# A change to a kernel

A Trainium2 kernel in raw Bass. Each change is traced through the code before it is run; then its result is given, and at the end why.

## The inputs

The reference program's inputs, by name, type and shape:

~~~text
x: float32 [32, 128, 128]
ctx_768: float32 [32, 128, 96]
L0_xattn_ln1_g: float32 [128]
L0_xattn_ln1_b: float32 [128]
L0_xattn_Wq1: float32 [128, 1024]
L0_xattn_Wk1: float32 [128, 1024]
L0_xattn_Wv1: float32 [128, 1024]
L0_xattn_Wo1: float32 [1024, 128]
L0_xattn_bo1: float32 [128]
L0_xattn_ln2_g: float32 [128]
L0_xattn_ln2_b: float32 [128]
L0_xattn_Wq2: float32 [128, 1024]
L0_xattn_Wk2: float32 [96, 1024]
L0_xattn_Wv2: float32 [96, 1024]
L0_xattn_Wo2: float32 [1024, 128]
L0_xattn_bo2: float32 [128]
L0_xattn_ln3_g: float32 [128]
L0_xattn_ln3_b: float32 [128]
L0_xattn_Wp: float32 [128, 1024]
L0_xattn_bp: float32 [1024]
L0_xattn_Wf2: float32 [512, 128]
L0_xattn_bf2: float32 [128]
L1_xattn_Wq: float32 [128, 128]
L1_xattn_bq: float32 [128]
L1_xattn_Wk: float32 [96, 128]
L1_xattn_bk: float32 [128]
L1_xattn_Wv: float32 [96, 128]
L1_xattn_bv: float32 [128]
L1_xattn_Wo: float32 [128, 128]
L1_xattn_bo: float32 [128]
L1_xattn_ln_g: float32 [128]
L1_xattn_ln_b: float32 [128]
L1_xattn_W1: float32 [128, 512]
L1_xattn_b1: float32 [512]
L1_xattn_W2: float32 [512, 128]
L1_xattn_b2: float32 [128]
L2_xattn_Wq: float32 [128, 1024]
L2_xattn_Wk: float32 [96, 1024]
L2_xattn_Wv: float32 [96, 1024]
L2_xattn_Wo: float32 [1024, 128]
L2_xattn_bo: float32 [128]
L2_xattn_gamma: float32 [128]
L2_xattn_beta: float32 [128]
L3_xattn_Wq: float32 [128, 128]
L3_xattn_Wk: float32 [128, 96]
L3_xattn_Wv: float32 [128, 96]
L3_xattn_Wo: float32 [128, 128]
L3_xattn_bo: float32 [128]
~~~

## The kernel

This version passes the check below. Parts that the changes do not touch are left out, as marked.

~~~python
from contextlib import ExitStack
from dataclasses import dataclass
import concourse.bass as bass
from concourse import mybir
FP32 = mybir.dt.float32
ALU = mybir.AluOpType
ACT = mybir.ActivationFunctionType
AX = mybir.AxisListType
BATCHES, TOKENS, DIM = 32, 128, 128
CTX = 96
HEADS = 16
WIDE = 64
# ... lines 13 to 15 left out
FF_HIDDEN = 4 * DIM
BANK = 512
START_COUNT = 10
SLOT_HEADS = 8
# ... lines 20 to 39 left out
    def plus(self, k):
        return At(self.n + k, self.i)
    def times(self, per, k=0):
        if self.i is None:
            return per * self.n + k
        return self.i * per + (per * self.n + k)
# ... lines 46 to 48 left out
class Ring:
# ... lines 50 to 55 left out
        for _, _, engine in order:
            self.per_step[engine] += 1
        self.engine = {name: engine for fills in (order, *other_orders.values()) for name, _, engine in fills}
# ... lines 59 to 68 left out
    def bank(self, name, at):
        return self.fill[name, at.n] % self.BANKS
    def before(self, name, at):
# ... lines 72 to 74 left out
        engine, base = self.at_fill[n]
        return engine, (base if at.i is None else at.i * self.per_step[engine] + base)
def pipeline(engine, step, first, last, steady_first, steady_last, before_loop=lambda: None):
# ... lines 78 to 88 left out
    for _ in range(count):
        nc.tensor.matmul(to, ident[:, :], ident[:, :], start=True, stop=True)
def build(nc, a, out):
    ctx = ExitStack()
    with ctx:
        def sb(name, shape):
            return ctx.enter_context(nc.sbuf_tensor(name, shape, FP32))
        def sem(name):
            return ctx.enter_context(nc.semaphore(name))
        x = sb("x", [TOKENS, BATCHES, DIM])
        ctxT = sb("ctxT", [CTX + 1, BATCHES, TOKENS])
        ident = sb("ident", [128, 128])
        ones_row = CTX
        W = {}
# ... lines 103 to 110 left out
            W["L3", w + "T"] = sb(f"L3_w{w}T", [128, DIM])
        bq = sb("bq", [128, 1])
        head_mask = sb("head_mask", [128, SLOT_HEADS])
        quad_mask = sb("quad_mask", [128, 4])
        wp = sb("wp", [DIM, 2 * FF_HIDDEN])
        wf2 = sb("wf2", [128, 4, DIM])
        w1 = sb("w1", [DIM, FF_HIDDEN])
        w2 = sb("w2", [128, 4, DIM])
        bp = sb("bp", [128, 8])
        b1 = sb("b1", [128, 4])
        norm = {n: (sb(f"{n}_g", [DIM, 1]), sb(f"{n}_b", [DIM, 1])) for n in ("ln1", "ln2", "ln3", "L1_ln", "L2_ln")}
        bias = {n: sb(f"bias_{n}", [128, DIM]) for n in ("L0a", "L0b", "L0ff", "L1", "L1ff", "L2", "L3")}
# ... lines 123 to 127 left out
        early = BATCHES // 4
        groups = ("x_first", "x_early", "x", "ctx", "ln1", "L0a_qk_0", "L0a_qk_1", "L0a", "L0b", "L0ff", "L1", "L2", "L3")
        loaded = {g: sem(f"loaded_{g}") for g in groups}
        stored = sem("stored")
        loads = dict.fromkeys(loaded, 0)
        def load(queue, group, dst, src):
            loads[group] += 16
            queue.dma_start(dst, src).then_inc(loaded[group], 16)
        def column(v):
            return v.rearrange("(p a) -> p a", a=1)
        x_dram = a["x"].rearrange("b p d -> p b d")
        out_dram = out.rearrange("b p d -> p b d")
        def load_norm(queue, group, norm_name, g, b):
            load(queue, group, norm[norm_name][0][:, :], column(a[g]))
            load(queue, group, norm[norm_name][1][:, :], column(a[b]))
        def load_wide(queue, group, layer, suffix, ctx_rows):
# ... lines 144 to 148 left out
        with nc.Block() as block:
            @block.sync
            def _(sp):
                load(sp, "x_first", x[:, 0:2, :], x_dram[:, 0:2, :])
                for w in ("q", "k"):
                    load(sp, "L0a_qk_0", W["L0a", w][:, 0:BANK], a[f"L0_xattn_W{w}1"][:, 0:BANK])
                load_norm(sp, "ln1", "ln1", "L0_xattn_ln1_g", "L0_xattn_ln1_b")
            @block.gpsimd
            def _(pool):
                nc.gpsimd.memset(ident[:, :], 0.0).then_inc(consts_ready, 1)
                pool.wait_ge(consts_ready, 1)
                nc.gpsimd.affine_select(out=ident[:, :], in_=ident[:, :], compare_op=ALU.not_equal, fill=1.0,
                                        base=0, pattern=[[-1, 128]], channel_multiplier=1).then_inc(consts_ready, 1)
# ... lines 162 to 202 stand in the diff
            pool.wait_ge(ones_row_ready, part + 1)
        def set_masks(pool):
            nc.gpsimd.memset(head_mask[:, :], 1.0).then_inc(mask_ready, 1)
            steps = 1
# ... lines 207 to 219 left out
        with nc.sbuf_tensor("ctx_rows", [TOKENS, BATCHES, CTX], FP32) as ctx_rows:
            with nc.allow_non_contiguous_dma(reason="a few hundred bias elements, once"):
                first = Layer("L0a", W["L0a", "q"], W["L0a", "k"], W["L0a", "v"], W["L0a", "o"], bias["L0a"],
# ... lines 223 to 238 left out
        feed_forward(nc, "L0ff", x, x, wp, wf2, bp, bias["L0ff"], norm["ln3"], ident, minus_half, eps, gated=True,
                     waits=[(loaded["L0ff"], loads["L0ff"])])
        with nc.sbuf_tensor("y", [TOKENS, BATCHES, DIM], FP32) as y:
# ... lines 242 to 244 left out
            feed_forward(nc, "L1ff", x, y, w1, w2, b1, bias["L1ff"], norm["L1_ln"], ident, minus_half, eps, gated=False,
                         waits=[(loaded["L1"], loads["L1"])])
# ... lines 247 to 250 left out
        wide_and_narrow(nc, wide, narrow, x, ctxT, ident, minus_half, eps, quad_mask,
                        [(loaded["L2"], loads["L2"]), (loaded["L3"], loads["L3"])], (out_dram, stored))
@dataclass
class Setup:
    ctx_rows: object
    ctx_loaded: tuple
    weights: list
    weights_loaded: tuple
# ... lines 259 to 267 stand in the diff
    loop_steps = BATCHES - 8
# ... lines 269 to 275 stand in the diff
    half_rows = 64
    GROUP = 4
    PAIR = 2 * TOKENS
    def here(at, lag):
        return 0 <= at.n + lag < items
    def layer_of(at):
        return layers[at.n // BATCHES]
# ... lines 283 to 286 left out
    with ExitStack() as ctx:
        def sb(tile, shape):
            return ctx.enter_context(nc.sbuf_tensor(f"{name}_{tile}", shape, FP32))
        def sem(signal):
            return ctx.enter_context(nc.semaphore(f"{name}_{signal}"))
        rows_h = sb("rows_h", [TOKENS, DIM])
        hT = sb("hT", [DIM, 2, 2, TOKENS])
        cT = sb("cT", [CTX, 2, 2, TOKENS])
        qT = [sb("qT_0", [128, 2, GROUP, 2, TOKENS]), sb("qT_1", [128, 1, GROUP, 2, TOKENS])]
        kT = [sb("kT_0", [128, 2, GROUP, 2, TOKENS]), sb("kT_1", [128, 1, GROUP, 2, TOKENS])]
# ... lines 297 to 303 stand in the diff
        table_loader = sb("table_loader", [TOKENS, 1])
        moments = sb("moments", [TOKENS, 2, 2])
        var_eps = sb("var_eps", [TOKENS, 2, 1])
        rstd = sb("rstd", [TOKENS, 2, 1])
        row_max = sb("row_max", [TOKENS, 2, SLOT_HEADS])
        neg_max = sb("neg_max", [TOKENS, SLOT_HEADS])
# ... lines 310 to 314 left out
        emptied = {"act": sem("ring_emptied_act"), "dve": sem("ring_emptied_dve")}
# ... lines 316 to 321 left out
        max_ready = [sem("max_ready_0"), sem("max_ready_1")]
        neg_max_ready = sem("neg_max_ready")
        shifted = sem("shifted")
        exp_ready = [sem("exp_ready_0"), sem("exp_ready_1")]
# ... lines 326 to 331 stand in the diff
            return at.times(1, k + contexts_before[at.n // BATCHES] - BATCHES * (at.n // BATCHES))
        def bank(fill, at):
            return ring_banks[:, ring.bank(fill, at), :]
        def await_filled(engine, fill, at):
            engine.wait_ge(filled[ring.engine[fill]], ring.count(fill, at))
        def await_emptied(engine, fill, at):
            engine.wait_ge(emptied[ring.engine[fill]], ring.count(fill, at))
        def await_all(engine, ready):
            for semaphore, value in ready:
                engine.wait_ge(semaphore, value)
        def steps(engine, step, before_loop=lambda n: None):
            t = first
            for n, start in enumerate(loop_starts):
# ... lines 345 to 347 left out
                with engine.Fori(0, loop_steps // TURN) as turn:
                    i = turn * TURN
                    for k in range(TURN):
                        step(At(start + k, i))
                t = start + loop_steps
            for t in range(t, last + 1):
                step(At(t))
        def slot_probs(at, s):
# ... lines 356 to 362 stand in the diff
            def start_fill(fill, at):
                before = ring.before(fill, at)
                if before:
                    pe.wait_ge(emptied[before[0]], before[1])
                return bank(fill, at)
            def filled_by(instruction, fill):
                instruction.then_inc(filled[ring.engine[fill]], 1)
            def score(at, s):
                halves = at.plus(s - at.n % 2)
                await_emptied(pe, "qb", halves)
                await_emptied(pe, "kb", halves)
# ... lines 374 to 379 left out
                for i in range(GROUP):
                    for r in range(2):
                        part = slice(half_rows * r, half_rows * (r + 1))
# ... lines 383 to 397 stand in the diff
                for m in range(2):
                    last = nc.tensor.matmul(to[:, PAIR * m:PAIR * (m + 1)], w[0:src_rows, 128 * (c + m):128 * (c + m + 1)],
                                            src, start=True, stop=True)
                filled_by(last, fill)
            def kv_pair(at):
                layer = layer_of(at)
                tile = cT if layer.from_context else hT
                return tile[0:layer.kv_rows, at.n // 2 % 2, :, :]
            def queries_keys(at, n):
                layer = layer_of(at)
                if n == 0:
                    if at.n % BATCHES < 2 and at.i is None:
                        await_all(pe, layer.qk_loaded[at.n % BATCHES])
                    if at.n % 2 == 0:
                        await_emptied(pe, "hT", at.plus(1))
# ... lines 413 to 418 left out
            def values(at, n):
                layer = layer_of(at)
                if n == 0 and starts_layer(at):
                    await_all(pe, layer.rest_loaded)
                to = start_fill(f"v{n}", at)
                filled_by(nc.tensor.matmul(to[:, :], kv_pair(at)[:, at.n % 2, :],
                                           layer.wv[0:layer.kv_rows, BANK * n:BANK * (n + 1)],
# ... lines 426 to 439 stand in the diff
                pe.wait_ge(rows_h_ready, at.times(1, 1))
                filled_by(nc.tensor.transpose(start_fill("hT", at)[:, 0:TOKENS], rows_h[:, :], ident[:, :]), "hT")
            def project_out(at):
                await_emptied(pe, "PV0", at)
                to = start_fill("Wo", at)
                for c in range(chunks):
                    if c == GROUP:
                        await_emptied(pe, "PV1", at)
# ... lines 448 to 450 left out
            def turn_context(at, n):
# ... lines 452 to 454 left out
                for k in range(4):
                    last = nc.tensor.transpose(to[0:CTX, TOKENS * k:TOKENS * (k + 1)], setup.ctx_rows[:, 4 * n + k, :],
                                               ident[:, :])
                filled_by(last, f"ctx{n}")
            def turn_weights(at):
                await_all(pe, setup.weights_loaded)
                to = start_fill("weights", at)
                for n, (stored, _, cols) in enumerate(setup.weights):
                    last = nc.tensor.transpose(to[0:cols, DIM * n:DIM * (n + 1)], stored[:, 0:cols], ident[:, :])
                filled_by(last, "weights")
# ... lines 465 to 493 stand in the diff
            steps(pe, step)
        @block.scalar
        def _(act):
            nc.scalar.activation(table_loader[:, :], eps[:, :], ACT.Exp)
            def copied(to, src):
                nc.scalar.activation(to, src, ACT.Copy).then_inc(emptied["act"], 1)
            def exponentiate_0(at, r):
                if r == 0:
# ... lines 502 to 507 stand in the diff
                                                scale=layer_of(at).scale, bias=neg_max[:, n:n + 1],
                                                accum_out=sums[:, r, 0, i:i + 1])
                done.then_inc(exp_ready[0], 1)
            def exponentiate_1(at):
                act.wait_ge(shifted, at.times(1, 1))
                nc.scalar.activation(slot_probs(at, 1), slot_probs(at, 1), ACT.Exp,
                                     scale=layer_of(at).scale).then_inc(exp_ready[1], 1)
            def projections(at, n):
                for fill, tiles in (("qa" if n == 0 else "qb", qT), ("ka" if n == 0 else "kb", kT)):
# ... lines 517 to 547 stand in the diff
            def statistics(at):
                p = at.n % 2
                if at.n in x_loaded and at.i is None:
                    dve.wait_ge(*x_loaded[at.n])
# ... lines 552 to 555 left out
            def normalise(at):
# ... lines 557 to 559 left out
                if at.n >= 1:
                    await_filled(dve, "hT", at.plus(-1))
# ... lines 562 to 565 left out
            def row_maxima(at, s):
                dve.wait_ge(scores_full[s], at.times(1, 1))
                nc.vector.tensor_reduce(row_max[:, s, :], slot(s), AX.X, ALU.max).then_inc(max_ready[s], 1)
                dve.wait_ge(max_ready[s], at.times(1, 1))
            def negate_maxima(at):
                if at.n >= 1:
                    dve.wait_ge(exp_ready[0], at.times(2, 0))
                nc.vector.tensor_scalar(neg_max[:, :], row_max[:, 0, :], -layer_of(at).scale, None,
                                        ALU.mult).then_inc(neg_max_ready, 1)
            def subtract_maxima(at):
                nc.vector.tensor_tensor(slot_probs(at, 1), slot(1),
                                        row_max[:, 1, :].unsqueeze(2).to_broadcast([TOKENS, SLOT_HEADS, TOKENS]),
                                        ALU.subtract).then_inc(shifted, 1)
            def add_up(at):
                dve.wait_ge(exp_ready[1], at.times(1, 1))
                nc.vector.tensor_reduce(sums[:, :, 1, :], slot_probs(at, 1).rearrange("p (r i) k -> p r i k", r=2),
                                        AX.X, ALU.add).then_inc(sum_ready, 1)
            def invert(at, s):
                if s == 0:
                    dve.wait_ge(exp_ready[0], at.times(2, 2))
                else:
                    dve.wait_ge(sum_ready, at.times(1, 1))
# ... lines 588 to 602 stand in the diff
                if starts_layer(at):
                    await_all(dve, layer_of(at).norm_loaded)
                nc.vector.tensor_scalar(hT[:, at.n // 2 % 2, at.n % 2, :], bank("hT", at)[:, 0:TOKENS],
                                        norm[0][:, :], norm[1][:, :], ALU.mult, ALU.add).then_inc(emptied["dve"], 1)
            def finish(at):
                await_filled(dve, "Wo", at)
                dve.wait_ge(x_bias_ready, at.times(1, 1))
                nc.vector.tensor_tensor(x[:, batch(at), :], bank("Wo", at)[:, 0:DIM], x_bias[:, at.n % 2, :],
                                        ALU.add).then_inc(emptied["dve"], 1)
            def turned_weights(at):
                await_filled(dve, "weights", at)
                for n, (_, turned, cols) in enumerate(setup.weights):
# ... lines 615 to 647 stand in the diff
            steps(dve, step, before_loop)
        @block.gpsimd
        def _(pool):
            def inverse_deviation(at):
# ... lines 652 to 659 left out
            def add_bias(at):
                if starts_layer(at):
                    await_all(pool, layer_of(at).rest_loaded)
                if at.n >= 2:
                    await_emptied(pool, "Wo", at.plus(-2))
                nc.gpsimd.tensor_tensor(x_bias[:, at.n % 2, :], x[:, batch(at), :], layer_of(at).bias[:, :],
                                        ALU.add).then_inc(x_bias_ready, 1)
            def stage_context(at):
                if at.i is None and batch(at) % 4 == 0:
                    n = batch(at) // 4
                    await_emptied(pool, f"ctx{n}", At(min(t for t in turns if n in turns[t])))
                if contexts_before[at.n // BATCHES] + at.n % BATCHES >= 4 or at.i is not None:
                    await_filled(pool, "v1", at.plus(-4))
                nc.gpsimd.tensor_copy(cT[:, at.n // 2 % 2, at.n % 2, :], ctxT[0:CTX, batch(at), :]).then_inc(cT_ready, 1)
            def divide(at, s):
                pool.wait_ge(inverted[s], at.times(1, 1))
                to = slot_probs(at, s).rearrange("p (r i) k -> p r i k", r=2)
# ... lines 677 to 699 stand in the diff
            def before_loop(n):
                if n == 1:
                    await_emptied(pool, "ctx7", At(max(turns)))
            steps(pool, step, before_loop)
def narrow_attention(nc, N, x, dst, ctxT, ident, head_mask, waits):
    order = [("T0", 0, "act"), ("T1", 0, "act"), ("Wo", -1, "dve"), ("T2", 0, "act"), ("T3", 0, "act"),
             ("qk", 2, "act"), ("v", 1, "dve"), ("hT", 3, "dve"), ("sum", 0, "dve"), ("PV", 0, "dve")]
    first, last = -3, BATCHES
    steady_first, steady_last = 3, BATCHES - 4
    ring = Ring(order, range(first, last + 1), BATCHES, {})
    GROUP = 4
    QUAD = DIM // 4
    SKEW = QUAD + NARROW
    def here(at, lag):
        return 0 <= at.n + lag < BATCHES
    with ExitStack() as ctx:
        def sb(name, shape):
            return ctx.enter_context(nc.sbuf_tensor(f"{N.name}_{name}", shape, FP32))
        def sem(name):
            return ctx.enter_context(nc.semaphore(f"{N.name}_{name}"))
        rows_h = sb("rows_h", [TOKENS, DIM])
        hT = sb("hT", [DIM, 2, TOKENS])
# ... lines 722 to 728 left out
        oT = sb("oT", [128, TOKENS])
        probs = sb("probs", [TOKENS, 2, 2, SLOT_HEADS, TOKENS])
        probsT = sb("probsT", [TOKENS, HEADS, TOKENS])
# ... lines 732 to 737 left out
        emptied = {"act": sem("ring_emptied_act"), "dve": sem("ring_emptied_dve")}
# ... lines 739 to 748 left out
        block = ctx.enter_context(nc.Block())
        def bank(name, at):
            return ring_banks[:, ring.bank(name, at), :]
        def await_filled(engine, name, at):
            engine.wait_ge(filled[ring.engine[name]], ring.count(name, at))
        def await_emptied(engine, name, at):
            engine.wait_ge(emptied[ring.engine[name]], ring.count(name, at))
# ... lines 756 to 760 left out
        def _(pe):
# ... lines 762 to 764 left out
            def start_fill(name, at):
                before = ring.before(name, at)
                if before:
                    pe.wait_ge(emptied[before[0]], before[1])
                return bank(name, at)
            def filled_by(instruction, name):
                instruction.then_inc(filled[ring.engine[name]], 1)
            def score(at):
# ... lines 773 to 794 left out
            def queries_keys(at):
                await_emptied(pe, "hT", at)
# ... lines 797 to 801 left out
            def values(at):
                to = start_fill("v", at)
                filled_by(nc.tensor.matmul(to[:, 0:DIM], cT[0:N.kv_rows, at.n % 2, :], N.wv[0:N.kv_rows, 0:DIM],
                                           start=True, stop=True), "v")
            def weigh(name, at):
                if name == "sum":
                    if at.n == 0:
                        pe.wait_ge(ones_ready, 1)
                    await_emptied(pe, "T3", at)
                else:
                    await_emptied(pe, "v", at)
# ... lines 813 to 824 left out
                filled_by(nc.tensor.transpose(start_fill("hT", at)[:, 0:TOKENS], rows_h[:, :], ident[:, :]), "hT")
            def project_out(at):
                await_emptied(pe, "PV", at)
                filled_by(nc.tensor.matmul(start_fill("Wo", at)[:, 0:DIM], oT[:, :], N.wo[:, :],
                                           start=True, stop=True), "Wo")
# ... lines 830 to 851 left out
        def _(act):
            nc.scalar.activation(table_loader[:, :], ident[:, 0:1], ACT.Exp)
            def copied(to, src):
                nc.scalar.activation(to, src, ACT.Copy).then_inc(emptied["act"], 1)
            def exponentiate_0(at, r):
# ... lines 857 to 863 left out
            def exponentiate_1(at):
                act.wait_ge(shifted, at.times(1, 1))
                part = probs[:, at.n % 2, 1, :, :]
                nc.scalar.activation(part, part, ACT.Exp, scale=N.scale).then_inc(exp_ready[1], 1)
            def projections(at):
                p = at.n % 2
                await_filled(act, "qk", at)
                if at.n >= 2:
                    act.wait_ge(keys_apart, at.times(1, -1))
                src = bank("qk", at)
                nc.scalar.activation(qT[:, p, :], src[:, 0:TOKENS], ACT.Identity, bias=N.q_bias[:, :])
                copied(kT[:, p, :], src[:, TOKENS:2 * TOKENS])
            def turned_probs(at, n):
                await_filled(act, f"T{n}", at)
                copied(probsT[:, GROUP * n:GROUP * (n + 1), :].rearrange("p h t -> p (h t)"), bank(f"T{n}", at))
# ... lines 879 to 890 left out
        def _(dve):
# ... lines 892 to 897 left out
            def row_maxima(at, s):
                dve.wait_ge(scores_full, at.times(1, 1))
                nc.vector.tensor_reduce(row_max[:, s, :], scores[:, s, :, :, :].rearrange("p r i k -> p (r i) k"),
                                        AX.X, ALU.max).then_inc(max_ready[s], 1)
                dve.wait_ge(max_ready[s], at.times(1, 1))
            def negate_maxima(at):
                if at.n >= 1:
                    dve.wait_ge(exp_ready[0], at.times(2, 0))
                nc.vector.tensor_scalar(neg_max[:, :], row_max[:, 0, :], -N.scale, None,
                                        ALU.mult).then_inc(neg_max_ready, 1)
            def subtract_maxima(at):
                nc.vector.tensor_tensor(probs[:, at.n % 2, 1, :, :],
                                        scores[:, 1, :, :, :].rearrange("p r i k -> p (r i) k"),
                                        row_max[:, 1, :].unsqueeze(2).to_broadcast([TOKENS, SLOT_HEADS, TOKENS]),
                                        ALU.subtract).then_inc(shifted, 1)
            def values(at):
                await_filled(dve, "v", at)
                nc.vector.tensor_copy(v[:, at.n % 2, :, :].rearrange("p g (j k) -> p g j k", k=SKEW)[:, :, :, 0:NARROW],
                                      bank("v", at)[:, 0:DIM].rearrange("p (g j d) -> p g j d", j=4, d=NARROW)
                                      ).then_inc(emptied["dve"], 1)
            def divide(at):
                await_filled(dve, "sum", at)
                nc.vector.reciprocal(invT[:, :], bank("sum", at)[:, 0:TOKENS]).then_inc(emptied["dve"], 1)
                await_emptied(dve, "sum", at)
                await_filled(dve, "PV", at)
                nc.vector.tensor_tensor(oT[:, :], bank("PV", at)[:, 0:TOKENS], invT[:, :],
                                        ALU.mult).then_inc(emptied["dve"], 1)
            def turned_h(at):
                await_filled(dve, "hT", at)
                nc.vector.tensor_copy(hT[:, at.n % 2, :], bank("hT", at)[:, 0:TOKENS]).then_inc(emptied["dve"], 1)
            def finish(at):
                await_filled(dve, "Wo", at)
                nc.vector.tensor_tensor(dst[:, at.index, :], bank("Wo", at)[:, 0:DIM], N.bias[:, :],
                                        ALU.add).then_inc(emptied["dve"], 1)
# ... lines 932 to 947 left out
        def _(pool):
            for semaphore, value in waits:
                pool.wait_ge(semaphore, value)
            def copy_rows(at):
                if at.n >= 1:
                    await_filled(pool, "hT", at.plus(-1))
                nc.gpsimd.tensor_copy(rows_h[:, :], x[:, at.index, :]).then_inc(rows_h_ready, 1)
            def stage_context(at):
# ... lines 956 to 976 left out
def wide_and_narrow(nc, W, N, x, ctxT, ident, minus_half, eps, head_mask, waits, store):
    order = [("w.q0", 2, "act"), ("w.k0", 2, "act"), ("n.T0", -3, "act"), ("n.T1", -3, "act"), ("w.Wo", -1, "dve"),
# ... lines 979 to 982 left out
    first, last = -4, BATCHES + 2
# ... lines 984 to 990 left out
    GROUP = 4
    QUAD = DIM // 4
    SKEW = QUAD + NARROW
    def here(at, lag):
        return 0 <= at.n + lag < BATCHES
    with ExitStack() as ctx:
        def sb(name, shape):
            return ctx.enter_context(nc.sbuf_tensor(f"{W.name}{N.name}_{name}", shape, FP32))
        def sem(name):
            return ctx.enter_context(nc.semaphore(f"{W.name}{N.name}_{name}"))
# ... lines 1001 to 1040 left out
        emptied = {"act": sem("ring_emptied_act"), "dve": sem("ring_emptied_dve")}
# ... lines 1042 to 1061 left out
        block = ctx.enter_context(nc.Block())
        def bank(name, at):
            return ring_banks[:, ring.bank(name, at), :]
        def await_filled(engine, name, at):
            engine.wait_ge(filled[ring.engine[name]], ring.count(name, at))
        def await_emptied(engine, name, at):
            engine.wait_ge(emptied[ring.engine[name]], ring.count(name, at))
# ... lines 1069 to 1079 left out
            def start_fill(name, at):
                before = ring.before(name, at)
                if before:
                    pe.wait_ge(emptied[before[0]], before[1])
                return bank(name, at)
            def filled_by(instruction, name):
                instruction.then_inc(filled[ring.engine[name]], 1)
# ... lines 1087 to 1288 left out
            def copied(to, src):
                nc.scalar.activation(to, src, ACT.Copy).then_inc(emptied["act"], 1)
# ... lines 1291 to 1648 left out
def feed_forward(nc, layer, x, src, w_in, w_out, b_in, bias_out, norm, ident, minus_half, eps, *, gated, waits):
    SIZE = 2
    GROUPS = BATCHES // SIZE
    CHUNKS = FF_HIDDEN // 128
# ... lines 1653 to 1655 left out
    def here(at, lag):
        return 0 <= at.n + lag < GROUPS
    with ExitStack() as ctx:
        def sb(name, shape):
            return ctx.enter_context(nc.sbuf_tensor(f"{layer}_{name}", shape, FP32))
        def sem(name):
            return ctx.enter_context(nc.semaphore(f"{layer}_{name}"))
# ... lines 1663 to 1669 left out
        hT = sb("hT", [DIM, 2, SIZE * TOKENS])
# ... lines 1671 to 1694 left out
        block = ctx.enter_context(nc.Block())
# ... lines 1696 to 1878 left out
~~~

## The check

Each version is built for the chip and then run in the instruction-level simulator with its race detector on. The run must end, and the outputs must be finite and agree with the reference within bounds. A version can fail by a data race, a semaphore race, a deadlock, NaN or inf, wrong values, a read of memory that it has not written, or a refusal by the build. The simulator fills memory that was never written with NaN and refuses most reads of bytes that still belong to an earlier tile. The race detector takes semaphore waits and drains, with what follows from them, as order. Queue order serves between TensorE's matmuls and transposes, except in the row-tile case below; on another engine it does not order a compute instruction's write after an earlier compute instruction's read, whatever the distance. It also counts as data races, when nothing orders them, two engines on one PSUM bank and 32-partition quadrant, reads included; two matmuls from different row tiles of one tiling mode into one bank and quadrant; and two Pool instructions in which different Q7 cores both read or both write the same 16 partitions, the cores being counted from each operand's start partition. A wait on an engine's compute instruction covers its earlier compute instructions. Most reads of SBUF or PSUM bytes last written under another tensor's name are refused, padding included.

## Change 1, to the kernel above

~~~diff
--- before.py
+++ after.py
@@ -162,41 +162,48 @@
                 nc.gpsimd.memset(minus_half[:, :], -0.5).then_inc(consts_ready, 1)
                 nc.gpsimd.memset(eps[:, :], EPS).then_inc(consts_ready, 1)
                 pool.wait_ge(consts_ready, 4)
-        def later_loads(sp):
-            for w in ("q", "k"):
-                load(sp, "L0a_qk_1", W["L0a", w][:, BANK:], a[f"L0_xattn_W{w}1"][:, BANK:])
-            load(sp, "x_early", x[:, 2:early, :], x_dram[:, 2:early, :])
-            load(sp, "L0a", W["L0a", "v"][:, :], a["L0_xattn_Wv1"])
-            load(sp, "L0a", W["L0a", "o"][:, :, :], a["L0_xattn_Wo1"].rearrange("(c p) n -> p c n", p=128))
-            load(sp, "L0a", bias["L0a"][:, :], a["L0_xattn_bo1"].partition_broadcast(128))
-            load(sp, "x", x[:, early:, :], x_dram[:, early:, :])
-            load(sp, "ctx", ctx_rows[:, :, :], a["ctx_768"].rearrange("b p d -> p b d"))
-            for w in ("q", "k", "v", "o"):
-                src = a[f"L3_xattn_W{w}"]
-                load(sp, "L3", W["L3", w][:, 0:src.shape[1]], src)
-            load(sp, "L3", bias["L3"][:, :], a["L3_xattn_bo"].partition_broadcast(128))
-            load_norm(sp, "L0b", "ln2", "L0_xattn_ln2_g", "L0_xattn_ln2_b")
-            load_wide(sp, "L0b", "L0b", "2", CTX)
-            load_norm(sp, "L0ff", "ln3", "L0_xattn_ln3_g", "L0_xattn_ln3_b")
-            load(sp, "L0ff", wp[:, :], a["L0_xattn_Wp"])
-            load(sp, "L0ff", wf2[:, :, :], a["L0_xattn_Wf2"].rearrange("(c p) n -> p c n", p=128))
-            load(sp, "L0ff", bp[:, :], a["L0_xattn_bp"].rearrange("(c p) -> p c", p=128))
-            load(sp, "L0ff", bias["L0ff"][:, :], a["L0_xattn_bf2"].partition_broadcast(128))
-            load(sp, "L1", bq[:, :], column(a["L1_xattn_bq"]))
-            load(sp, "L1", W["L1", "q"][:, :], a["L1_xattn_Wq"])
-            for w in ("k", "v"):
-                load(sp, "L1", W["L1", w][0:CTX, :], a[f"L1_xattn_W{w}"])
-                load(sp, "L1", W["L1", w][ones_row:ones_row + 1, :],
-                     a[f"L1_xattn_b{w}"].rearrange("(a n) -> a n", a=1))
-            load(sp, "L1", W["L1", "o"][:, :], a["L1_xattn_Wo"])
-            load(sp, "L1", bias["L1"][:, :], a["L1_xattn_bo"].partition_broadcast(128))
-            load_norm(sp, "L1", "L1_ln", "L1_xattn_ln_g", "L1_xattn_ln_b")
-            load(sp, "L1", w1[:, :], a["L1_xattn_W1"])
-            load(sp, "L1", w2[:, :, :], a["L1_xattn_W2"].rearrange("(c p) n -> p c n", p=128))
-            load(sp, "L1", b1[:, :], a["L1_xattn_b1"].rearrange("(c p) -> p c", p=128))
-            load(sp, "L1", bias["L1ff"][:, :], a["L1_xattn_b2"].partition_broadcast(128))
-            load_norm(sp, "L2", "L2_ln", "L2_xattn_gamma", "L2_xattn_beta")
-            load_wide(sp, "L2", "L2", "", CTX)
+        def later_loads(sp, t):
+            if t == -7:
+                for w in ("q", "k"):
+                    load(sp, "L0a_qk_1", W["L0a", w][:, BANK:], a[f"L0_xattn_W{w}1"][:, BANK:])
+                load(sp, "x_early", x[:, 2:early, :], x_dram[:, 2:early, :])
+                load(sp, "L0a", W["L0a", "v"][:, :], a["L0_xattn_Wv1"])
+                load(sp, "L0a", W["L0a", "o"][:, :, :], a["L0_xattn_Wo1"].rearrange("(c p) n -> p c n", p=128))
+                load(sp, "L0a", bias["L0a"][:, :], a["L0_xattn_bo1"].partition_broadcast(128))
+                load(sp, "x", x[:, early:, :], x_dram[:, early:, :])
+                load(sp, "ctx", ctx_rows[:, :, :], a["ctx_768"].rearrange("b p d -> p b d"))
+                for w in ("q", "k", "v", "o"):
+                    src = a[f"L3_xattn_W{w}"]
+                    load(sp, "L3", W["L3", w][:, 0:src.shape[1]], src)
+                load(sp, "L3", bias["L3"][:, :], a["L3_xattn_bo"].partition_broadcast(128))
+            if t == BATCHES - 7:
+                load_norm(sp, "L0b", "ln2", "L0_xattn_ln2_g", "L0_xattn_ln2_b")
+                load_wide(sp, "L0b", "L0b", "2", CTX)
+            if t == BATCHES - 3:
+                load_norm(sp, "L0ff", "ln3", "L0_xattn_ln3_g", "L0_xattn_ln3_b")
+                load(sp, "L0ff", wp[:, :], a["L0_xattn_Wp"])
+                load(sp, "L0ff", bp[:, :], a["L0_xattn_bp"].rearrange("(c p) -> p c", p=128))
+            if t == BATCHES - 2:
+                load(sp, "L0ff", wf2[:, :, :], a["L0_xattn_Wf2"].rearrange("(c p) n -> p c n", p=128))
+                load(sp, "L0ff", bias["L0ff"][:, :], a["L0_xattn_bf2"].partition_broadcast(128))
+                load(sp, "L1", bq[:, :], column(a["L1_xattn_bq"]))
+                load(sp, "L1", W["L1", "q"][:, :], a["L1_xattn_Wq"])
+            if t == BATCHES - 1:
+                for w in ("k", "v"):
+                    load(sp, "L1", W["L1", w][0:CTX, :], a[f"L1_xattn_W{w}"])
+                    load(sp, "L1", W["L1", w][ones_row:ones_row + 1, :],
+                         a[f"L1_xattn_b{w}"].rearrange("(a n) -> a n", a=1))
+                load(sp, "L1", W["L1", "o"][:, :], a["L1_xattn_Wo"])
+                load(sp, "L1", bias["L1"][:, :], a["L1_xattn_bo"].partition_broadcast(128))
+                load_norm(sp, "L1", "L1_ln", "L1_xattn_ln_g", "L1_xattn_ln_b")
+            if t == BATCHES:
+                load(sp, "L1", w1[:, :], a["L1_xattn_W1"])
+                load(sp, "L1", w2[:, :, :], a["L1_xattn_W2"].rearrange("(c p) n -> p c n", p=128))
+                load(sp, "L1", b1[:, :], a["L1_xattn_b1"].rearrange("(c p) -> p c", p=128))
+                load(sp, "L1", bias["L1ff"][:, :], a["L1_xattn_b2"].partition_broadcast(128))
+            if t == 2 * BATCHES:
+                load_norm(sp, "L2", "L2_ln", "L2_xattn_gamma", "L2_xattn_beta")
+                load_wide(sp, "L2", "L2", "", CTX)
         def set_ones_row(pool, part):
             batches = slice(early * part, early * (part + 1))
             nc.gpsimd.memset(ctxT[ones_row:ones_row + 1, batches, :], 1.0).then_inc(ones_row_ready, 1)
@@ -259,9 +266,11 @@
     set_ones_row: object
     set_masks: object
 def wide_attention(nc, name, layers, x, x_loaded, ctxT, ident, minus_half, eps, setup, sync_program):
-    order = [("qa", 3, "act"), ("ka", 3, "act"), ("Wo", -1, "dve"), ("T0", 0, "act"), ("T1", 0, "act"),
-             ("qb", 3, "act"), ("kb", 3, "act"), ("T2", 0, "act"), ("T3", 0, "act"),
-             ("v0", 1, "dve"), ("v1", 1, "dve"), ("hT", 5, "dve"), ("PV0", 0, "dve"), ("PV1", 0, "dve")]
+    order = [("v0", 1, "act"), ("v1", 1, "act"), ("hT", 5, "dve"), ("Wo", -1, "dve"), ("qa", 4, "act"),
+             ("ka", 4, "act"), ("qb", 4, "act"), ("kb", 4, "act"), ("PV0", 0, "act"), ("PV1", 0, "act")]
+    SQUARE = 32
+    SQUARES = TOKENS // SQUARE
+    LANDED = 16 * SQUARES * SQUARES
     items = BATCHES * len(layers)
     first, last = -7, items
     TURN = 4
@@ -269,7 +278,7 @@
     loop_starts = (1, BATCHES + 1)
     turns = {BATCHES - 6: (0, 1), **{BATCHES - 5 + n: (n + 2,) for n in range(6)}}
     weights_step = items - 1
-    other_orders = {t: order[:2] + [(f"ctx{n}", 0, "act") for n in groups] + order[2:] for t, groups in turns.items()}
+    other_orders = {t: order[:8] + [(f"ctx{n}", 0, "act") for n in groups] + order[8:] for t, groups in turns.items()}
     other_orders[weights_step] = [("weights", 0, "dve")] + order
     ring = Ring(order, range(first, last + 1), items, other_orders)
     chunks = INNER // 128
@@ -297,7 +306,8 @@
         v = sb("v", [TOKENS, 2, INNER])
         oT = sb("oT", [128, chunks, TOKENS])
         probs = sb("probs", [TOKENS, 2, 2, SLOT_HEADS, TOKENS])
-        probsT = sb("probsT", [TOKENS, HEADS, TOKENS])
+        squares = sb("squares", [TOKENS, 2, SQUARES, HEADS, SQUARE])
+        probsT = sb("probsT", [TOKENS, 2, SQUARES, HEADS, SQUARE])
         x_bias = sb("x_bias", [TOKENS, 2, DIM])
         stats = sb("stats", [TOKENS, 2, 6])
         wait_carrier = sb("wait_carrier", [TOKENS, 1])
@@ -326,6 +336,8 @@
         sum_ready = sem("sum_ready")
         inverted = [sem("inverted_0"), sem("inverted_1")]
         divided = sem("divided")
+        squares_turned = sem("squares_turned")
+        probsT_landed = [sem("probsT_landed_0"), sem("probsT_landed_1")]
         block = ctx.enter_context(nc.Block())
         contexts_before = [BATCHES * sum(layer.from_context for layer in layers[:n]) for n in range(len(layers))]
         def contexts(at, k):
@@ -356,7 +368,23 @@
             return probs[:, at.n % 2, s, :, :]
         def projected(tiles, at, s):
             return tiles[s][:, at.n // 2 % 2 if s == 0 else 0, :, :, :]
-        block.sync(sync_program)
+        def landed(engine, at):
+            engine.wait_ge(probsT_landed[at.n % 2], at.times(LANDED // 2, LANDED - LANDED // 2 * (at.n % 2)))
+        @block.sync
+        def _(sp):
+            def spread(at):
+                p = at.n % 2
+                sp.wait_ge(squares_turned, at.times(2, 2))
+                if at.n >= 2:
+                    await_filled(sp, "PV1", at.plus(-2))
+                for i in range(SQUARES):
+                    for j in range(SQUARES):
+                        sp.dma_start(probsT[SQUARE * j:SQUARE * (j + 1), p, i, :, :],
+                                     squares[SQUARE * i:SQUARE * (i + 1), p, j, :, :]).then_inc(probsT_landed[p], 16)
+            for t in range(first, last + 1):
+                sync_program(sp, t)
+                if here(At(t), 1):
+                    spread(At(t + 1))
         @block.tensor
         def _(pe):
             keep_clock(nc, scores[:, 0, 0, 0, :], ident, START_COUNT)
@@ -383,15 +411,6 @@
                         last = nc.tensor.matmul(scores[:, s, r, i, :], q[part, i, at.n % 2, :], k[part, i, at.n % 2, :],
                                                 start=True, stop=True, tile_position=(half_rows * r, 0))
                 last.then_inc(scores_full[s], 1)
-            def transpose_probs(at, n):
-                s, r = divmod(n, 2)
-                if r == 0:
-                    pe.wait_ge(divided, at.times(2, s + 1))
-                to = start_fill(f"T{n}", at)
-                for i in range(GROUP):
-                    last = nc.tensor.transpose(to[:, TOKENS * i:TOKENS * (i + 1)],
-                                               slot_probs(at, s)[:, GROUP * r + i, :], ident[:, :])
-                filled_by(last, f"T{n}")
             def project_T(fill, at, w, src, src_rows, n):
                 to = start_fill(fill, at)
                 c = GROUP * (at.n % 2) + 2 * n
@@ -426,14 +445,14 @@
                                            start=True, stop=True), f"v{n}")
             def weigh(at, s):
                 await_emptied(pe, f"v{s}", at)
-                await_emptied(pe, f"T{2 * s + 1}", at)
+                landed(pe, at)
                 to = start_fill(f"PV{s}", at)
                 for i in range(GROUP):
                     for r in range(2):
                         h = 2 * (GROUP * s + i) + r
                         last = nc.tensor.matmul(to[WIDE * r:WIDE * (r + 1), TOKENS * i:TOKENS * (i + 1)],
                                                 v[:, at.n % 2, WIDE * h:WIDE * (h + 1)],
-                                                probsT[:, SLOT_HEADS * s + GROUP * r + i, :],
+                                                probsT[:, at.n % 2, :, SLOT_HEADS * s + GROUP * r + i, :],
                                                 start=True, stop=True, tile_position=(0, WIDE * r))
                 filled_by(last, f"PV{s}")
             def transpose_h(at):
@@ -465,29 +484,22 @@
             def step(t):
                 if t.n == weights_step:
                     turn_weights(t)
-                if here(t, 1):
-                    score(t.plus(1), 0)
-                    score(t.plus(1), 1)
-                if here(t, 3):
-                    queries_keys(t.plus(3), 0)
-                if t.i is None:
-                    for n in turns.get(t.n, ()):
-                        turn_context(t, n)
-                if here(t, -1):
-                    project_out(t.plus(-1))
-                if here(t, 0):
-                    transpose_probs(t, 0)
-                    transpose_probs(t, 1)
-                if here(t, 3):
-                    queries_keys(t.plus(3), 1)
-                if here(t, 0):
-                    transpose_probs(t, 2)
-                    transpose_probs(t, 3)
+                if here(t, 2):
+                    score(t.plus(2), 0)
+                    score(t.plus(2), 1)
                 if here(t, 1):
                     values(t.plus(1), 0)
                     values(t.plus(1), 1)
                 if here(t, 5):
                     transpose_h(t.plus(5))
+                if here(t, -1):
+                    project_out(t.plus(-1))
+                if here(t, 4):
+                    queries_keys(t.plus(4), 0)
+                    queries_keys(t.plus(4), 1)
+                if t.i is None:
+                    for n in turns.get(t.n, ()):
+                        turn_context(t, n)
                 if here(t, 0):
                     weigh(t, 0)
                     weigh(t, 1)
@@ -502,6 +514,8 @@
                     act.wait_ge(neg_max_ready, at.times(1, 1))
                     if at.n >= 1:
                         act.wait_ge(inverted[0], at.times(1, 0))
+                    if at.n >= 2:
+                        act.wait_ge(squares_turned, at.times(2, -3))
                 for i in range(GROUP):
                     n = GROUP * r + i
                     done = nc.scalar.activation(slot_probs(at, 0)[:, n, :], scores[:, 0, r, i, :], ACT.Exp,
@@ -517,31 +531,35 @@
                     await_filled(act, fill, at)
                     copied(projected(tiles, at, at.n % 2)[:, 2 * n:2 * n + 2, :, :].rearrange("p c b t -> p (c b t)"),
                            bank(fill, at))
-            def turned_probs(at, n):
-                await_filled(act, f"T{n}", at)
-                copied(probsT[:, GROUP * n:GROUP * (n + 1), :].rearrange("p h t -> p (h t)"), bank(f"T{n}", at))
+            def values(at, n):
+                await_filled(act, f"v{n}", at)
+                copied(v[:, at.n % 2, BANK * n:BANK * (n + 1)], bank(f"v{n}", at))
+            def weighted(at, s):
+                await_filled(act, f"PV{s}", at)
+                copied(oT[:, GROUP * s:GROUP * (s + 1), :].rearrange("p c t -> p (c t)"), bank(f"PV{s}", at))
             def turned_context(at, n):
                 await_filled(act, f"ctx{n}", at)
                 copied(ctxT[0:CTX, 4 * n:4 * n + 4, :].rearrange("p b t -> p (b t)"), bank(f"ctx{n}", at)[0:CTX, :])
             def step(t):
-                if here(t, 3):
-                    projections(t.plus(3), 0)
+                if here(t, 2):
+                    exponentiate_0(t.plus(2), 0)
+                if here(t, 1):
+                    values(t.plus(1), 0)
+                    values(t.plus(1), 1)
+                if here(t, 2):
+                    exponentiate_0(t.plus(2), 1)
+                if here(t, 4):
+                    projections(t.plus(4), 0)
+                if here(t, 2):
+                    exponentiate_1(t.plus(2))
+                if here(t, 4):
+                    projections(t.plus(4), 1)
                 if t.i is None:
                     for n in turns.get(t.n, ()):
                         turned_context(t, n)
-                if here(t, 1):
-                    exponentiate_0(t.plus(1), 0)
                 if here(t, 0):
-                    turned_probs(t, 0)
-                    turned_probs(t, 1)
-                if here(t, 3):
-                    projections(t.plus(3), 1)
-                if here(t, 0):
-                    turned_probs(t, 2)
-                    turned_probs(t, 3)
-                if here(t, 1):
-                    exponentiate_0(t.plus(1), 1)
-                    exponentiate_1(t.plus(1))
+                    weighted(t, 0)
+                    weighted(t, 1)
             steps(act, step)
         @block.vector
         def _(dve):
@@ -588,15 +606,14 @@
                 if at.n >= 1:
                     dve.wait_ge(divided, at.times(2, s - 1))
                 nc.vector.reciprocal(inv_sum[:, :, s, :], sums[:, :, s, :]).then_inc(inverted[s], 1)
-            def values(at):
-                for n in range(2):
-                    await_filled(dve, f"v{n}", at)
-                    nc.vector.tensor_copy(v[:, at.n % 2, BANK * n:BANK * (n + 1)],
-                                          bank(f"v{n}", at)).then_inc(emptied["dve"], 1)
-            def weighted(at, s):
-                await_filled(dve, f"PV{s}", at)
-                nc.vector.tensor_copy(oT[:, GROUP * s:GROUP * (s + 1), :].rearrange("p c t -> p (c t)"),
-                                      bank(f"PV{s}", at)).then_inc(emptied["dve"], 1)
+            def turn_squares(at, s):
+                dve.wait_ge(divided, at.times(2, s + 1))
+                if at.n >= 2:
+                    landed(dve, at.plus(-2))
+                nc.vector.transpose(squares[:, at.n % 2, :, SLOT_HEADS * s:SLOT_HEADS * (s + 1), :]
+                                    .rearrange("p j h a -> p h j a"),
+                                    slot_probs(at, s).rearrange("p h (j b) -> p h j b", b=SQUARE)
+                                    ).then_inc(squares_turned, 1)
             def turned_h(at):
                 await_filled(dve, "hT", at)
                 norm = layer_of(at).norm
@@ -615,33 +632,30 @@
                     done = nc.vector.tensor_copy(turned[0:cols, :], bank("weights", at)[0:cols, DIM * n:DIM * (n + 1)])
                 done.then_inc(emptied["dve"], 1)
             def step(t):
-                if here(t, 1):
-                    row_maxima(t.plus(1), 0)
-                    negate_maxima(t.plus(1))
-                if here(t, 0):
-                    add_up(t)
-                    invert(t, 1)
+                if here(t, 2):
+                    row_maxima(t.plus(2), 0)
+                    negate_maxima(t.plus(2))
+                    row_maxima(t.plus(2), 1)
+                if here(t, 5):
+                    turned_h(t.plus(5))
+                if here(t, 2):
+                    subtract_maxima(t.plus(2))
+                if here(t, -1):
+                    finish(t.plus(-1))
+                if here(t, 1):
+                    turn_squares(t.plus(1), 1)
                 if t.n == weights_step:
                     turned_weights(t)
-                if here(t, 1):
-                    row_maxima(t.plus(1), 1)
-                    subtract_maxima(t.plus(1))
-                if here(t, -1):
-                    finish(t.plus(-1))
-                if here(t, 5):
-                    normalise(t.plus(5))
+                if here(t, 2):
+                    invert(t.plus(2), 0)
+                if here(t, 6):
+                    normalise(t.plus(6))
                 if here(t, 7):
                     statistics(t.plus(7))
-                if here(t, 1):
-                    values(t.plus(1))
-                if here(t, 5):
-                    turned_h(t.plus(5))
-                if here(t, 0):
-                    weighted(t, 0)
-                if here(t, 1):
-                    invert(t.plus(1), 0)
-                if here(t, 0):
-                    weighted(t, 1)
+                if here(t, 2):
+                    add_up(t.plus(2))
+                    invert(t.plus(2), 1)
+                    turn_squares(t.plus(2), 0)
             def before_loop(n):
                 if n == 0:
                     dve.wait_ge(*x_loaded["rest"])
@@ -677,23 +691,18 @@
                 nc.gpsimd.tensor_tensor(to, to, inv_sum[:, :, s, :].unsqueeze(3)
                                         .to_broadcast([TOKENS, 2, GROUP, TOKENS]), ALU.mult).then_inc(divided, 1)
             def step(t):
-                if here(t, 0):
-                    divide(t, 1)
+                if here(t, 5) and layer_of(t.plus(5)).from_context:
+                    stage_context(t.plus(5))
+                if here(t, 1):
+                    add_bias(t.plus(1))
+                if here(t, 2):
+                    divide(t.plus(2), 0)
                 if here(t, 7):
                     inverse_deviation(t.plus(7))
-                early_context = here(t, 5) and layer_of(t.plus(5)).from_context
-                if early_context and not here(t, 1):
-                    stage_context(t.plus(5))
-                if here(t, 1):
-                    add_bias(t.plus(1))
-                if here(t, 1) and t.n == -1:
-                    divide(t.plus(1), 0)
-                if early_context and here(t, 1):
-                    stage_context(t.plus(5))
-                if here(t, 1) and t.n != -1:
-                    divide(t.plus(1), 0)
+                if here(t, 2):
+                    divide(t.plus(2), 1)
                 if t.i is None and t.n - min(turns) in range(4):
-                    pool.wait_ge(divided, t.plus(1).times(2, 1))
+                    pool.wait_ge(divided, t.plus(2).times(2, 2))
                     setup.set_ones_row(pool, t.n - min(turns))
                 if t.n == max(turns):
                     setup.set_masks(pool)
~~~

### Trace

1. The hunks, in order.
 - `later_loads(sp, t)`: the same DMAs spread over t = -7, 25, 29, 30, 31, 32 and 64; `loads` and `loaded[...]` are touched.
 - `order`: T0..T3 go, lags change, v and PV move to "act", `LANDED` = 16·4·4 = 256.
 - `other_orders`: ctx fills come after kb; weights stays first.
 - New `squares`; `probsT` becomes two-deep and blocked.
 - New semaphores `squares_turned` and `probsT_landed[2]`.
 - The sync program gains `spread`: 16 DMAs for each item.
 - PE: `transpose_probs` goes, `weigh` uses `landed`, the step is reordered.
 - ACT: one extra wait in `exponentiate_0`; `values` and `weighted` arrive; reordered.
 - DVE: `turn_squares` arrives; reordered, with `turned_weights` now after `finish`.
 - Pool: reordered, lags up by one.

2. Loads. `range(first, last + 1)` runs -7..64 with two layers (`loop_starts` has two entries, items = 64), so every branch is reached, 64 included. Group totals are unchanged, and L0ff and L1 are counted before `feed_forward` reads `loads`. L0b goes out at t = 25, after spread(25), which depends only on DVE step 24; its first use is turned_h(32) at step 27. The lines that build the first layer's load counts are left out.

3. Ring order against PE. PE issues weights, v0, v1, hT, Wo, qa, ka, qb, kb, ctx, PV0, PV1, exactly `order` with its insertions. ACT empties v0, v1, qa, ka, qb, kb, ctx, PV0, PV1: the same order. DVE normally empties hT, then Wo: also the same. The weights step is taken up in step 9.

4. Layout. For quadrant i, `turn_squares` gives squares[32i+b, j, h, a] = probs[32i+a, h, 32j+b]. The DMA puts that at probsT[32j+b, i, h, a]. So `probsT[:, p, :, h, :]` has key on the partition and (i, a) = query on the free axis, as the old transpose gave. DVE's transpose works in 32×32 blocks from SBUF to SBUF. The DMA steps partitions in dim 0 only, with 512 contiguous fp32 per row, which is legal.

5. Counts of the new path. DVE emits (n,0) at the end of step n-2 and (n,1) in step n-1, so `squares_turned` is 2n+2 after (n,1), the value `spread` awaits. `exponentiate_0` awaits 2n-3 = 2(n-2)+1, after (n-2,0). `landed`: n=0 gives 256, n=1 gives 128+128=256, n=2 gives 512; in the loop four items add 512 to i's term, two items per parity. Can increments of item n+2 meet item n's wait? spread(n+2) awaits both PV1(n) filled and turn_squares(n+2), the latter behind `landed(dve, n)`. No. The full count is always awaited, as the Trainium skill's DMA page requires.

6. Reuse. probsT parity: `await_filled(sp, "PV1", at.plus(-2))` covers the old matmuls. squares: DVE awaits `landed` of n-2. v: ACT's values(n) waits for PE's v fill in step n-1, behind weigh(n-2). oT: weighted(n) waits for PV, behind project_out(n-1). Probs slot 1: subtract_maxima(n) writes what turn_squares(n-2,1) read; between them DVE awaits its own `max_ready`, an increment of a later DVE instruction, which covers the read. hT: transpose_h(n) follows values(n-4) on PE. qT_1: queries_keys(m) follows score(m-2). All close.

7. Deadlock. With a four-bank ring, qb needs hT emptied, kb needs Wo emptied, and PV0/PV1 need qa/ka emptied. In DVE step t, turned_h and finish precede invert and add_up; add_up needs exponentiate_1, which needs qa and ka, which PE issues without awaiting DVE's later work. weigh(t) needs spread(t), fed by DVE step t-1. No cycle. stage_context(t+5) needs v1(t+1), issued early in PE step t.

8. Space, bytes per partition, partly inferred: x 16384, ctxT 16384, ctx_rows 12288, probs, squares and probsT 16384 each: 94208. v 8192, qT and kT 24576, oT 4096: 131072. Three wide layers at about 16384 each: 180224. L1 and L3 about 6144, feed-forward weights 10240, biases 3584, ident 512, hT and cT 4096, x_bias and rows_h 1536: about 206336, plus small tiles, against about 208 KiB. It appears to fit; hidden lines keep this from being exact.

9. Weights step. At t.n = 63 the ring has `weights` first. Items 64 and up do not exist, so the fills are weights = f, Wo(62) = f+1, PV0(63) = f+2, PV1(63) = f+3; step 64 has Wo(63) = f+4. `scores` takes 2·2·4·128·4 = 8192 bytes, four of the eight banks, so the ring has at most four. With four, f and f+4 share a bank, and `start_fill("Wo", 63)` awaits `emptied["dve"]` at the count the ring gives weights, call it C+1, with Wo(62) at C+2.

10. Which DVE instruction makes C+1? The old step ran `turned_weights(t)` before `finish(t.plus(-1))`. The new one runs `finish(t.plus(-1))` first, then `turn_squares` (item 64, absent), then `turned_weights(t)`. So finish(62) raises the count to C+1 while the weights bank is still unread; `done.then_inc(emptied["dve"], 1)` makes C+2. PE's wait for Wo(63) is met by the wrong release.

11. Does another wait order Wo(63) behind `turned_weights`? project_out(63) awaits PV0(63) and PV1(63), emptied by ACT after weigh(63). weigh(63) awaits v, emptied by ACT, and `landed(63)`, whose source turn_squares(63,1) ran in DVE step 62. PV0(63) at f+2 reuses f-2 = PV0(62), and PV1(63) reuses PV1(62), both ACT's. Pool's last add_bias awaits Wo(61). None depends on DVE past finish(62), and a wait on finish covers only earlier DVE work. Thus TensorE's write of Wo(63) is unordered with the `tensor_copy` reads of `bank("weights", at)` over the same partitions. With three banks, PV1(63) at f+3 would meet the same false release.

12. Forecast: waits are still satisfiable, since finish(62) gets its Wo fill, so no hang is expected. Timing may leave the values intact, but the order is absent on every schedule, and the Trainium skill's PSUM page makes a TensorE write beside a VectorE read on one bank and quadrant a collision. A data race on the weights bank is expected to be the first failure; the tight space sum and the hidden load counts are lesser risks.

Verdict before the run: it fails with a data race (chance of passing: 8 in 100).

### Result

The version failed with a data race.

~~~text
PsumBankConflict: PSUM bank conflict (core 0): PE WRITE(L0_ring) and the earlier DVE READ(L0_ring) both use PSUM bank 4, partitions 0-31, and nothing orders them: the earlier instruction is DVE instruction #963 and engine PE is only synchronized with DVE instructions through #959.
Prior Instruction I-5412 : DVE TensorCopy out=[dt.float32@L3_woT_set:[[128, 128], [1, 128]]] in=[dt.float32@L0_ring_set+384:[[2048, 128], [1, 128]]]  update:S[L0_ring_emptied_dve]++1
Current Instruction I-3391 :  PE Matmult wait:S[L0_ring_emptied_dve]>=127 out=[dt.float32@L0_ring_set:[[2048, 128], [1, 128]]] in=[dt.float32@L0b_wo_set:[[1024, 128], [1, 128]], dt.float32@L0_oT_set:[[1024, 128], [1, 128]]] start_tensor_calc=True stop_tensor_calc=False tile_size=(128, 128) tile_position=(0, 0) 
~~~

## Trying a fix

Step 10 found it: #963 is the last `turned_weights` copy, PE's 127 is the weights release, and #959, `finish(62)`, supplies that count first. The repair makes DVE release weights before Wo(62), matching the ring's fill order; the other printed release sequences already match theirs.

~~~diff
--- before.py
+++ after.py
@@ -641,10 +641,10 @@
                 if here(t, 2):
                     subtract_maxima(t.plus(2))
-                if here(t, -1):
-                    finish(t.plus(-1))
-                if here(t, 1):
-                    turn_squares(t.plus(1), 1)
                 if t.n == weights_step:
                     turned_weights(t)
+                if here(t, -1):
+                    finish(t.plus(-1))
+                if here(t, 1):
+                    turn_squares(t.plus(1), 1)
                 if here(t, 2):
                     invert(t.plus(2), 0)
~~~

The final weights copy now gives count 127 and `finish(62)` gives 128, so PE's wait covers the bank reads before Wo(63). PE fills weights before Wo(62), and `turned_weights` needs nothing from `finish(62)`, so no cycle arises. No tile or total changes. A fault in later layers or hidden load counts could still appear, but the printed orders close, which makes a pass likely. Chance of passing: 87 in 100.

The patched version passed the check.

The pass confirms that `turned_weights` before `finish(62)` restores the release order; it does not prove values on a chip, where the patched version was not run. The patch cures the fault and adds no wait. It gives up only starting `finish(62)` ahead of the weight copies. The message bears out that #959 is `finish(62)`: the read of #963 starts at offset 384, which is 3 · `DIM`, and #963 carries the increment of `done`, so it is the fourth and last weight copy. Moving `weights` behind `Wo` in `other_orders[weights_step]` and on PE would be another place for the repair; it was not tried.

## Why change 1 failed

The deciding rule is in the code: a cumulative count means a given release only if the engine releases in the ring's order. Before the change `turned_weights(t)` stood above `finish(t.plus(-1))`, which kept that order. The Trainium skill's PSUM page says that a TensorE write beside a VectorE read on one bank and quadrant raises `PSUM_COLLISION` and returns wrong data. No run shows such an overlap.

The trace in hindsight. The forecast was right, by the right cause. Steps 9 to 11 decided it. The four-bank ring in step 9 rested on the left-out shape of `scores`; the row step of 2048 fp32 in the message, 8192 bytes, agrees with it.

Step 1 is false in "lags up by one" for Pool: `divide(..., 0)` goes from `t.plus(1)` to `t.plus(2)`, `divide(..., 1)` goes up by two, from `t` to `t.plus(2)`, and `add_bias`, `stage_context` and `inverse_deviation` keep their lags. Step 2 leaves out a wait in "depends only on DVE step 24": spread(25) also waits for PV1(23), through `await_filled(sp, "PV1", at.plus(-2))`. That wait adds no order, since finish(23), which needs PV1(23), runs in DVE step 24 before turn_squares(25,1).

The load counts in step 2 and the space sum in step 8 rested partly on left-out lines. The patched version changes neither, and its pass settles both for the build and the simulator, and with them, for the repaired order, the absence of deadlock that step 7 argues.

To carry over. When a change reorders the steps of an engine that releases ring slots through one counting semaphore, check its release order against the ring's fill order in the special steps too, such as the one that adds a `weights` fill.
